# A change to a kernel

A Trainium2 kernel in raw Bass. Each change is traced through the code before it is run; then its result is given, and at the end why.

## The reference

~~~python
import numpy as np
import jax
import jax.numpy as jnp
def _softmax(x, axis=-1):
    return jax.nn.softmax(x, axis=axis)
def _gelu(x):
    return jax.nn.gelu(x, approximate=True)
def _silu(x):
    return jax.nn.silu(x)
def _sigmoid(x):
    return jax.nn.sigmoid(x)
def _layernorm(x, axis=-1, eps=1e-05):
    m = jnp.mean(x, axis=axis, keepdims=True)
    v = jnp.var(x, axis=axis, keepdims=True)
    return (x - m) / jnp.sqrt(v + eps)
def _scatter_add(tgt, idx, src, axis=0):
    return tgt.at[idx].add(src)
def _segment_sum(src, seg, n):
    return jax.ops.segment_sum(src, seg, n)
kernel_name = 'mk_gnn_resnorm_d1_gnn_r8_99b27d'
def setup_inputs(seed: int=0):
    np.random.seed(seed)
    _w = jnp.asarray
    def _rec_inputs():
        import jax
        import jax.numpy as jnp
        _gk = jax.random.key(seed)
        x = -0.0003713 + 1 * jax.random.normal(jax.random.fold_in(_gk, 1), (6250, 128), jnp.float32)
        _s = jax.random.randint(jax.random.fold_in(_gk, 2), (100000,), 0, 6250, jnp.int32)
        _d = jax.random.randint(jax.random.fold_in(_gk, 3), (100000,), 0, 6250, jnp.int32)
        _loop = jnp.arange(6250, dtype=jnp.int32)
        src = jnp.concatenate([_s, _d, _loop])
        dst = jnp.concatenate([_d, _s, _loop])
        _o = jnp.argsort(dst, stable=True)
        src = src[_o]
        dst = dst[_o]
        edge_attr_128 = 5.93493e-05 + 1.00006 * jax.random.normal(jax.random.fold_in(_gk, 11), (206250, 128), jnp.float32)
        return (x, src, dst, edge_attr_128)
    x, src, dst, edge_attr_128 = _rec_inputs()
    def _L0_gnn_setup():
        import jax, jax.numpy as jnp
        import numpy as np
        N_NODES = 12500
        N_EDGES = 75000
        HIDDEN = 128
        key = jax.random.key(seed)
        ks = jax.random.split(key, 12)
        s = 0.05
        x = jax.random.normal(ks[0], (N_NODES, HIDDEN), dtype=jnp.float32)
        edge_index = jax.random.randint(ks[1], (2, N_EDGES), 0, N_NODES, dtype=jnp.int64)
        edge_features = jax.random.normal(ks[2], (N_EDGES, HIDDEN), dtype=jnp.float32)
        global_feat = jax.random.normal(ks[3], (1, HIDDEN), dtype=jnp.float32)
        W_c = jax.random.normal(ks[4], (3 * HIDDEN, HIDDEN), dtype=jnp.float32) * s
        b_c = jnp.zeros((HIDDEN,), dtype=jnp.float32)
        W1 = jax.random.normal(ks[5], (HIDDEN, HIDDEN), dtype=jnp.float32) * s
        b1 = jnp.zeros((HIDDEN,), dtype=jnp.float32)
        W2 = jax.random.normal(ks[6], (HIDDEN, HIDDEN), dtype=jnp.float32) * s
        b2 = jnp.zeros((HIDDEN,), dtype=jnp.float32)
        W3 = jax.random.normal(ks[7], (HIDDEN, HIDDEN), dtype=jnp.float32) * s
        b3 = jnp.zeros((HIDDEN,), dtype=jnp.float32)
        return {'x': x, 'edge_index': edge_index, 'edge_features': edge_features, 'global_feat': global_feat, 'W_c': W_c, 'b_c': b_c, 'W1': W1, 'b1': b1, 'W2': W2, 'b2': b2, 'W3': W3, 'b3': b3}
    _L0_gnn_all = _L0_gnn_setup()
    _L0_gnn_in = {k: v for k, v in _L0_gnn_all.items() if k in ('global_feat', 'W_c', 'b_c', 'W1', 'b1', 'W2', 'b2', 'W3', 'b3')}
    del _L0_gnn_all
    return {'x': x, 'src': src, 'dst': dst, 'edge_attr_128': edge_attr_128, 'L0_gnn_global_feat': _L0_gnn_in['global_feat'], 'L0_gnn_W_c': _L0_gnn_in['W_c'], 'L0_gnn_b_c': _L0_gnn_in['b_c'], 'L0_gnn_W1': _L0_gnn_in['W1'], 'L0_gnn_b1': _L0_gnn_in['b1'], 'L0_gnn_W2': _L0_gnn_in['W2'], 'L0_gnn_b2': _L0_gnn_in['b2'], 'L0_gnn_W3': _L0_gnn_in['W3'], 'L0_gnn_b3': _L0_gnn_in['b3']}
def reference(x, src, dst, edge_attr_128, L0_gnn_global_feat, L0_gnn_W_c, L0_gnn_b_c, L0_gnn_W1, L0_gnn_b1, L0_gnn_W2, L0_gnn_b2, L0_gnn_W3, L0_gnn_b3):
    import jax
    import jax.numpy as jnp
    def _L0_gnn_ref(x, edge_index, edge_features, global_feat, W_c, b_c, W1, b1, W2, b2, W3, b3):
        import jax, jax.numpy as jnp
        import numpy as np
        N_NODES = 12500
        N_EDGES = 75000
        HIDDEN = 128
        n = x.shape[0]
        row = edge_index[0]
        edge_aggr = jnp.zeros((n, HIDDEN), dtype=x.dtype).at[row].add(edge_features)
        reps = n // global_feat.shape[0]
        global_expand = jnp.repeat(global_feat, reps, axis=0)
        combined = jnp.concatenate([x, edge_aggr, global_expand], axis=-1) @ W_c + b_c
        h = jax.nn.softplus(combined @ W1 + b1)
        h = jax.nn.softplus(h @ W2 + b2)
        return h @ W3 + b3
    edge_index = jnp.stack([src, dst])
    x = _layernorm(x + _L0_gnn_ref(x, edge_index, edge_attr_128, L0_gnn_global_feat, L0_gnn_W_c, L0_gnn_b_c, L0_gnn_W1, L0_gnn_b1, L0_gnn_W2, L0_gnn_b2, L0_gnn_W3, L0_gnn_b3), axis=-1)
    return x
_drawn_inputs = setup_inputs
def setup_inputs(seed=0):
    import zlib
    import numpy as np
    out = dict(_drawn_inputs(seed))
    spreads = {'L0_gnn_b_c': (0.0, 0.8),
     'L0_gnn_b1': (0.0, 0.8),
     'L0_gnn_b2': (0.0, 0.303),
     'L0_gnn_b3': (0.0, 0.1)}
    factors = {}
    for name, (base, spread) in spreads.items():
        noise = np.random.default_rng([zlib.crc32(name.encode()), seed]).standard_normal(out[name].shape)
        drawn = base * np.exp(spread * noise) if base else spread * noise
        out[name] = jnp.asarray(drawn.astype(out[name].dtype))
    for name, factor in factors.items():
        out[name] = (out[name] * factor).astype(out[name].dtype)
    return out
~~~

## The kernel

This version passes the check below. Parts that the changes do not touch are left out, as marked.

~~~python
import concourse.bass as bass
from concourse import mybir
from contextlib import ExitStack
def gnn_bucketed_edge_sum_mlp_layernorm(nc, x, xT, src, feats, glob, W_c, b_c, W1, b1, W2, b2, W3, b3, out):
    fp32, f16, bf16, i32 = mybir.dt.float32, mybir.dt.float16, mybir.dt.bfloat16, mybir.dt.int32
    ALU = mybir.AluOpType
    ACT = mybir.ActivationFunctionType
    AX = mybir.AxisListType
    P = 128
    N, D = x.shape
    E = src.shape[0]
    TP = 128
    COLS = E // TP
    REST = E - COLS * TP
    TILES = COLS + 1
    ROWS = 3
    TPB = 2
    NBAT = TILES // TPB
# ... lines 19 to 25 stand in the diff
    XS = 4
# ... lines 27 to 50 stand in the diff
    with ctx:
        def sb(name, shape, dt=fp32):
            return ctx.enter_context(nc.sbuf_tensor(name, shape, dt))
        def sem(name):
            return ctx.enter_context(nc.semaphore(name))
        ident = sb("ident", [P, P + 1])
# ... lines 57 to 59 left out
        ones16 = sb("ones16", [P, P], f16)
        keys_k = sb("keys_k", [P, K], f16)
# ... lines 62 to 77 stand in the diff
        def carve(words, dt=fp32):
            a = arena[:, at[0]:at[0] + words]
            at[0] += words
            return a if dt == fp32 else a.bitcast(dt)
        ids_i = carve(TILES, i32)
        local1 = carve(TILES)
        key16 = carve(TILES // 2, f16)
# ... lines 85 to 110 stand in the diff
        reach = sb("reach", [P, 4, P], bf16)
# ... lines 112 to 121 stand in the diff
        w3 = sb("w3", [P, D])
# ... lines 123 to 146 left out
        logv = sb("logv", [P, 2, CH])
# ... lines 148 to 155 stand in the diff
        pads_set = sem("pads_set")
        iota_set = sem("iota_set")
        zeros_set = sem("zeros_set")
        consts_set = sem("consts_set")
        bucket_set = sem("bucket_set")
        masks_set = sem("masks_set")
        tables16_set = sem("tables16_set")
        shifted = sem("shifted")
        keys_made = sem("keys_made")
        local_a = sem("local_a")
# ... lines 166 to 196 stand in the diff
        locals_set = sem("locals_set")
# ... lines 198 to 207 left out
        index_ready = sem("index_ready")
# ... lines 209 to 214 stand in the diff
        weights_loaded = sem("weights_loaded")
        x_loaded = sem("x_loaded")
        xt_loaded = sem("xt_loaded")
        ones_set = sem("ones_set")
# ... lines 219 to 248 left out
        def wait(eng, s, value):
            if not isinstance(value, int) or value > 0:
                eng.wait_ge(s, value)
        def halves(a):
            return [a[:, h * HALF:(h + 1) * HALF] for h in range(2)]
# ... lines 254 to 257 left out
        def _(sp):
            sp.dma_start(ids_i[0:TP, 0:COLS], src_v).then_inc(ids_loaded, 16)
            sp.wait_ge(pads_set, 1)
            sp.dma_start(ids_i[0:REST, COLS:TILES], src[COLS * TP:E].rearrange("(p t) -> p t", t=1))\
              .then_inc(ids_loaded, 16)
            def load(c, s):
                sp.dma_start(feat[0:TP, s, :, 0:D], feats_v[:, bass.ds(c * (CB * TPB), CB * TPB), :])\
                  .then_inc(feats_loaded[s], 16)
# ... lines 266 to 276 stand in the diff
                    wait(sp, moved, (c + 1 - XS) * CB)
                    load(c, s)
            for s in range(XS, 2 * XS):
                sp.wait_ge(moved, (s + 1 - XS) * CB)
                load(s, s - XS)
            with sp.Fori(2, BODIES) as i:
                for s in range(XS):
                    sp.wait_ge(moved, i * BODY + (s + 1 - XS) * CB)
                    load(i * XS + s, s)
            for c in range(BODIES * XS, CHUNKS):
                sp.wait_ge(moved, (c + 1 - XS) * CB)
                if c < CHUNKS - 1:
                    load(c, c % XS)
# ... lines 290 to 299 stand in the diff
                sp.dma_start(xt[:, t0 * NP_:(t0 + nt) * NP_], xT[:, t0 * NP_:(t0 + nt) * NP_])\
                  .then_inc(xt_loaded, 16)
            with sp.Fori(1, STEPS // MS) as i:
                for m in range(MS):
                    sp.wait_ge(summed, i * MS + (m + 1 - MS))
                    load_members(i * MS + m, m)
            for c, (t0, nt) in enumerate(chunks):
                sp.wait_ge(normed, t0 + nt)
# ... lines 308 to 311 left out
            sp.wait_ge(out_sent, 32 * NCH)
        @block.gpsimd
        def _(pool):
            pool.iota(ids_i[:, COLS:TILES], [[0, 1]], base=K * P, channel_multiplier=0).then_inc(pads_set, 1)
            pool.iota(keys_k[:, :], [[1, K]], base=0, channel_multiplier=0,
                      allow_small_or_imprecise_dtypes=True).then_inc(iota_set, 1)
            pool.memset(sums[:, :], 0.0).then_inc(zeros_set, 1)
# ... lines 319 to 345 stand in the diff
                pool.wait_ge(rows_ready, g + 1)
# ... lines 347 to 353 stand in the diff
                    for b in range(CB):
                        scatter(i * BODY + (s * CB + b), i * XS + s, s, b)
            scatter_body(0)
            with pool.Fori(1, BODIES) as i:
                scatter_body(i)
# ... lines 359 to 365 stand in the diff
                pool.wait_ge(evicted, s + 1)
                wait(pool, added, s)
                pool.nop(nofuse=True)
                pool.tensor_tensor(into, into, staged[:, m % 4, :], ALU.add).then_inc(added, 1)
# ... lines 370 to 374 left out
            def normalise(c):
                t0, nt = chunks[c]
                pool.wait_ge(shift_ready, c + 1)
                for t in range(nt):
                    part = xn[:, (t0 + t) * D:(t0 + t + 1) * D]
# ... lines 380 to 384 left out
        def _(dve):
# ... lines 386 to 389 left out
            for h in range(2):
# ... lines 391 to 394 left out
                dve.tensor_copy(key16[0:TP, a:b], local1.bitcast(i32)[0:TP, a:b]).then_inc(keys_made, 1)
            def masks():
                dve.wait_ge(masks_set, 3)
                dve.wait_ge(ones_set, 5)
# ... lines 399 to 410 stand in the diff
                dve.tensor_scalar(of_bucket[0:TP, k % 3, :], key16[0:TP, :], float(k), None, ALU.is_equal)\
# ... lines 412 to 417 left out
            dve.tensor_scalar(local1[0:TP, :], key16[0:TP, :], float(-P), 1.0, ALU.mult, ALU.add).then_inc(local_a, 1)
            dve.wait_ge(local_a, 1)
# ... lines 420 to 506 stand in the diff
                dve.tensor_tensor(hotc[0:TP, s % 2, :, :, :].rearrange("p b t k -> p (b t) k")[:, 0:n, :],
                                  keys_k[0:TP, :].unsqueeze(1).to_broadcast([TP, n, K]),
# ... lines 509 to 521 left out
            def permutation(g, b, c, s):
                wait(dve, moved, g - 3)
                if b == 0:
                    dve.wait_ge(slot_made, c + 1)
                for t in range(TPB):
                    dve.tensor_scalar(perm[0:TP, b, t, :], slot_no[0:TP, :, :].rearrange("p r b -> p (r b)"),
                                      slot_f[0:TP, s % 2, b * TPB + t:b * TPB + t + 1], None, ALU.is_equal)\
# ... lines 529 to 535 stand in the diff
                dve.wait_ge(reach_used, c * CB + n)
                dve.tensor_reduce(index_f[0:SLOTS, s % 2, 0:n],
                                  ps[0:SLOTS, GOTO + s % 2, 0:n * 3].rearrange("p (b j) -> p b j", j=3),
                                  AX.X, ALU.add).then_inc(index_a, 1)
# ... lines 540 to 546 stand in the diff
            for g in range(4):
# ... lines 548 to 576 left out
            dve.tensor_tensor(x3, x3, b3all[0:NP_, :].unsqueeze(1).to_broadcast([NP_, NT, D]), ALU.add)\
               .then_inc(xb_ready, 1)
# ... lines 579 to 585 stand in the diff
            for m in range(MS):
# ... lines 587 to 595 left out
            def residual(c):
                t0, nt = chunks[c]
                part = xn[:, t0 * D:(t0 + nt) * D]
# ... lines 599 to 638 left out
        def _(act):
# ... lines 640 to 645 left out
            act.dma_start(b3row[:, :], b3.rearrange("(a k) -> a k", a=1)).then_inc(weights_loaded, 16)
# ... lines 647 to 663 stand in the diff
                if not isinstance(c, int):
# ... lines 665 to 667 left out
            def take_rows(g, b, c):
                act.wait_ge(moved, g + 1)
                wait(act, scattered[b], c * 16)
# ... lines 671 to 711 left out
            def guess_rstd(c):
# ... lines 713 to 716 left out
                wait(act, shift_ready, c - 1)
                act.activation(guess[0:NP_, c % 2, 0:nt], logv[0:NP_, c % 2, 0:nt], ACT.Exp, scale=-0.5)\
                   .then_inc(guess_ready, 1)
            def evict_sums(s, m):
# ... lines 721 to 731 stand in the diff
# ... lines 732 to 736 left out
        def _(pe):
            pe.wait_ge(bucket_set, 2)
# ... lines 739 to 784 stand in the diff
                pe.wait_ge(hot_made, c + 1)
                wait(pe, slot_made, c - 1)
# ... lines 787 to 793 left out
                for b in range(nb):
                    mm = pe.matmul(out_[:, b, :, :], boff1_16[0:K, bass.ds(c * CB + b, 1)].to_broadcast([K, TP]),
# ... lines 796 to 798 left out
            def move(g, b, c, s, turn):
# ... lines 800 to 805 left out
                pe.wait_ge(perm_made, g * TPB + TPB)
                for r in range(ROWS):
                    for t in range(TPB):
                        mm = pe.matmul(ps[0:SLOTS, MOVED + b, r * ROWF:(r + 1) * ROWF],
                                       perm[0:TP, b, t, r * SLOTS:(r + 1) * SLOTS], feat[0:TP, s, b * TPB + t, :], start=(t == 0), stop=(t == TPB - 1))
                mm.then_inc(moved, 1)
            def goto(g, b, c, s):
# ... lines 813 to 824 stand in the diff
            def work(g, b, c, s, turn):
# ... lines 826 to 846 left out
            for part in range(2):
                mm = pe.matmul(ps[:, 4, part * D:(part + 1) * D], wc[:, part, :], eye, start=True, stop=True)
# ... lines 849 to 852 left out
            for part in range(2):
                mm = pe.matmul(ps[:, 5, (2 + part) * D:(3 + part) * D], wcT[:, part, :], w1[:, :],
                               start=True, stop=True)
            mm.then_inc(folded, 1)
# ... lines 857 to 860 left out
# ... lines 861 to 870 stand in the diff
            with pe.Fori(1, STEPS // MS) as i:
# ... lines 872 to 923 left out
~~~

## The check

Each version is built for the chip and then run in the instruction-level simulator with its race detector on. The run must end, and the outputs must be finite and agree with the reference within bounds. A version can fail by a data race, a semaphore race, a deadlock, NaN or inf, wrong values, a read of memory that it has not written, or a refusal by the build. The simulator fills memory that was never written with NaN and refuses most reads of bytes that still belong to an earlier tile.

## Change 1, to the kernel above

~~~diff
--- before.py
+++ after.py
@@ -19,7 +19,6 @@
     SLOTS = 120
     K = -(-N // P)
     KS = K + 1
-    LASTROW = 64
     ROWF = D + 1
     BLK = ROWS * ROWF
     CB = 4
@@ -27,24 +26,37 @@
     BODY = CB * XS
     BODIES = (NBAT - 1) // BODY
     CHUNKS = -(-NBAT // CB)
-    HALF = NBAT // 2
-    assert NBAT * TPB == TILES and 2 * HALF == NBAT and HALF <= 512 and KS <= LASTROW and 2 * LASTROW == P
+    STREAMS = CB
+    JB = CHUNKS * STREAMS
+    HALF = JB // 2
+    GAP = ROWS
+    assert NBAT * TPB == TILES and NBAT - HALF <= HALF <= 512
     assert (TP * TPB + K * (ROWS - 1)) // ROWS <= SLOTS <= P and ROWS * ROWF <= 512
     THIRD = {2: 256, 3: 171}[ROWS]
     assert all((n + ROWS - 1) * THIRD >> 9 == -(-n // ROWS) for n in range(TP * TPB + 1))
     MS = 8
-    FULL = NBAT * SLOTS // P
-    SURE = -(-(NBAT * SLOTS - KS * (P - 1)) // P)
-    STEPS = -(-(KS + FULL) // MS) * MS
-    FULLS = STEPS - KS
-    FHALF = -(-FULLS // 2)
+    QR = 4
+    TROWS = QR * P
+    TSHIFT = 9
+    assert TROWS == 1 << TSHIFT
+    STEPS = -(-((E + K * (STREAMS * GAP + TROWS - 1)) // TROWS) // MS) * MS
+    SURE = -(-(E + K * STREAMS * GAP) // TROWS)
+    ZTILES = 12
+    SPARE = 512
+    ZROWS = 48
+    ZEROS = -(-(TROWS - 1 + GAP) // ZROWS)
+    DROWS = STEPS * TROWS + STREAMS * SPARE + ZEROS * ZROWS
+    UNIT = 3
+    RUNITS = ROWF // UNIT
+    assert ROWF % UNIT == 0 and SLOTS * ROWS + ROWS <= SPARE and DROWS * RUNITS < 1 << 24 and STEPS <= 512
     NP_ = 125
     NT = N // NP_
     assert NP_ * NT == N
     EPS = 1e-5
     feats_v = feats[0:COLS * TP, :].rearrange("(p t) f -> p t f", t=COLS)
     src_v = src[0:COLS * TP].rearrange("(p t) -> p t", t=COLS)
-    buckets = nc.dram_tensor("buckets", (STEPS * P, BLK), fp32, kind="Internal").ap()
+    buckets = nc.dram_tensor("buckets", (DROWS, ROWF), fp32, kind="Internal").ap()
+    units = buckets.rearrange("r (u w) -> (r u) w", w=UNIT)
     x_v = x.rearrange("(t p) f -> p t f", p=NP_)
     out_v = out.rearrange("(t p) f -> p t f", p=NP_)
     ctx = ExitStack()
@@ -62,16 +74,12 @@
         block_no = sb("block_no", [P, P], f16)
         slot_no = sb("slot_no", [P, ROWS, SLOTS], f16)
         node_no = sb("node_no", [P, P], f16)
-        tile_no = sb("tile_no", [P, FULLS], f16)
-        part_no = sb("part_no", [P, 1])
-        part_node = sb("part_node", [P, 1])
-        blocks_rest = sb("blocks_rest", [P, 1])
-        both16 = sb("both16", [P, 2, LASTROW], f16)
-        upper16 = sb("upper16", [P, 2, LASTROW], f16)
-        upper = sb("upper", [P, 2, LASTROW])
-        used16 = sb("used16", [P, KS], f16)
+        tile_no = sb("tile_no", [P, STEPS], f16)
+        part_row = sb("part_row", [P, 1])
+        gap_rows = sb("gap_rows", [P, 1])
+        zero_no = sb("zero_no", [P, ZEROS])
         differ = sb("differ", [P, KS])
-        arena_words = max(2 * TILES + TILES // 2 + XS * CB * TPB * ROWF + 4 * TPB * ROWS * SLOTS + 4 * BLK + 7 * NBAT + FULLS,
+        arena_words = max(2 * TILES + TILES // 2 + XS * CB * TPB * ROWF + 4 * TPB * ROWS * SLOTS + 4 * BLK + 6 * JB + STEPS,
                           N + 3 * 4 * 4 * NP_)
         arena = sb("arena", [P, arena_words + 64])
         at = [0]
@@ -85,26 +93,23 @@
         feat = carve(XS * CB * TPB * ROWF).rearrange("p (s t f) -> p s t f", s=XS, f=ROWF)
         perm = carve(4 * TPB * ROWS * SLOTS).rearrange("p (s t n) -> p s t n", s=4, t=TPB)
         rows = carve(4 * BLK).rearrange("p (s n) -> p s n", s=4)
-        border = carve(NBAT)
-        count_f = carve(NBAT)
-        before_f = carve(NBAT)
-        tmp_f = carve(NBAT)
-        tmp_i = carve(NBAT, i32)
-        whole16 = carve(NBAT // 2, f16)
-        boff16 = carve(NBAT // 2, f16)
-        boff1_16 = carve(NBAT // 2, f16)
-        infull16 = carve(NBAT // 2, f16)
-        starts16 = carve(-(-FULLS // 2), f16)[:, 0:FULLS]
+        border = carve(JB)
+        count_f = carve(JB)
+        incl_f = carve(JB)
+        tmp_f = carve(JB)
+        tmp_i = carve(JB, i32)
+        whole16 = carve(JB // 2, f16)
+        boff1_16 = carve(JB // 2, f16)
+        starts16 = carve(-(-STEPS // 2), f16)[:, 0:STEPS]
         assert at[0] <= arena_words + 64
-        goto3 = sb("goto3", [P, NBAT, 3], bf16)
+        goto3 = sb("goto3", [P, JB, 3], bf16)
         hotc = sb("hotc", [P, 2, CB, TPB, K], f16)
         of_bucket = sb("of_bucket", [P, 3, TILES], f16)
         to_bucket = sb("to_bucket", [P, 2 * K - 1], f16)
         small = sb("small", [P, 12])
         small_i = sb("small_i", [P, 2], i32)
-        small16 = sb("small16", [P, 2], f16)
-        goto_s = sb("goto_s", [P, 2])
-        goto_s3 = sb("goto_s3", [P, 3], bf16)
+        small16 = sb("small16", [P, 1], f16)
+        zero_at = sb("zero_at", [P, ZEROS + STREAMS - 1], i32)
         window = sb("window", [1, STEPS], i32)
         slot_f = sb("slot_f", [P, 2, CB * TPB])
         picked = sb("picked", [P, CB * TPB, K])
@@ -112,10 +117,11 @@
         index_f = sb("index_f", [P, 2, CB])
         index = sb("index", [P, XS, CB], i32)
         sums = sb("sums", [P, KS * P])
-        zero_src = sums[:, 0:10 * BLK]
-        members = sb("members", [P, MS, BLK])
-        mark = sb("mark", [P, 4, ROWS, P])
+        zero_src = sums[:, 0:ZROWS * ROWF]
+        members = sb("members", [P, MS, QR * ROWF])
+        mark = sb("mark", [P, 4, QR, P])
         staged = sb("staged", [P, 4, P])
+        apart = sb("apart", [P, 2, P])
         wc = sb("wc", [P, 3, D])
         w1 = sb("w1", [P, D])
         w2 = sb("w2", [P, D])
@@ -148,8 +154,7 @@
         guess = sb("guess", [P, 2, CH])
         newt = sb("newt", [P, 2, 3, CH])
         ps = ctx.enter_context(nc.psum_tensor("ps", [P, 8, 512], fp32))
-        CNT, BOFF, NEED, SMALL = 0, 2, 4, 6
-        BORDER, STEP, WINDOW = 0, 2, 4
+        CNT, BOFF, RISE, SMALL, WINDOW = 0, 2, 4, 6, 7
         MOVED, RANK, GOTO = 0, 4, 6
         LIN1, LIN2, LIN3 = 2, 4, 6
         ids_loaded = sem("ids_loaded")
@@ -166,31 +171,30 @@
         local_made = sem("local_made")
         hot_counts_made = sem("hot_counts_made")
         hot_counted = sem("hot_counted")
+        counts_a = sem("counts_a")
+        counts_b = sem("counts_b")
         thirds_a = sem("thirds_a")
         thirds_b = sem("thirds_b")
         whole_made = sem("whole_made")
         boff_done = sem("boff_done")
-        boff_made = sem("boff_made")
-        need_done = sem("need_done")
-        count_made = sem("count_made")
+        border_made = sem("border_made")
+        boff1_made = sem("boff1_made")
+        gaps_added = sem("gaps_added")
         scanned = sem("scanned")
-        before_made = sem("before_made")
-        small_dve = sem("small_dve")
-        full_made = sem("full_made")
+        tiles_a = sem("tiles_a")
+        tiles_made = sem("tiles_made")
         base_done = sem("base_done")
-        ends_made = sem("ends_made")
-        ends_moved = sem("ends_moved")
-        infull_a = sem("infull_a")
-        infull_made = sem("infull_made")
-        border_done = sem("border_done")
-        border_made = sem("border_made")
-        rise_made = sem("rise_made")
+        base_a = sem("base_a")
+        base_made = sem("base_made")
+        places_a = sem("places_a")
+        places_made = sem("places_made")
         rise_done = sem("rise_done")
         goto_a = sem("goto_a")
-        goto_made = sem("goto_made")
         starts_made = sem("starts_made")
         window_done = sem("window_done")
         window_made = sem("window_made")
+        zero_at_made = sem("zero_at_made")
+        spare_zeroed = sem("spare_zeroed")
         zeroed = sem("zeroed")
         feats_loaded = [sem(f"feats_loaded{s}") for s in range(XS)]
         rest_loaded = sem("rest_loaded")
@@ -209,6 +213,8 @@
         scattered = [sem(f"scattered{s}") for s in range(4)]
         members_loaded = [sem(f"members_loaded{s}") for s in range(MS)]
         marked = sem("marked")
+        apart_made = sem("apart_made")
+        last_marked = sem("last_marked")
         summed = sem("summed")
         evicted = sem("evicted")
         added = sem("added")
@@ -266,11 +272,10 @@
             for s in range(XS):
                 load(s, s)
             sp.wait_ge(zeros_set, 1)
-            for lo, hi in ((0, KS), (KS + SURE, STEPS)):
-                for t in range(lo, hi, 10):
-                    n = min(10, hi - t)
-                    sp.dma_start(buckets[t * P:(t + n) * P, :].rearrange("(p n) f -> p (n f)", p=P),
-                                 zero_src[:, 0:n * BLK]).then_inc(zeroed, 16)
+            for t in range(SURE, STEPS, ZTILES):
+                n = min(ZTILES, STEPS - t)
+                sp.dma_start(buckets[t * TROWS:(t + n) * TROWS, :].rearrange("(p r) f -> p (r f)", p=P),
+                             zero_src[:, 0:n * QR * ROWF]).then_inc(spare_zeroed, 16)
             def load_body(i, chunks_now):
                 for s in range(chunks_now):
                     c = i * XS + s
@@ -290,10 +295,12 @@
             s, n = c % XS, (NBAT - c * CB) * TPB - 1
             sp.dma_start(feat[0:REST, s, n, 0:D], feats[COLS * TP:E, :]).then_inc(rest_loaded, 16)
             sp.dma_start(feat[0:TP, s, 0:n, 0:D], feats_v[:, COLS - n:COLS, :]).then_inc(feats_loaded[s], 16)
-            for o in range(4):
-                sp.wait_ge(scattered[o], (NBAT - o + 3) // 4 * 16)
+            for o in range(STREAMS):
+                sp.wait_ge(scattered[o], (NBAT - o + STREAMS - 1) // STREAMS * 16)
             def load_members(s, m):
-                sp.dma_start(members[:, m, :], buckets[bass.ds(s * P, P), :]).then_inc(members_loaded[m], 16)
+                sp.dma_start(members[:, m, :],
+                             buckets[bass.ds(s * TROWS, TROWS), :].rearrange("(p r) f -> p (r f)", r=QR))\
+                  .then_inc(members_loaded[m], 16)
             for m in range(MS):
                 load_members(m, m)
             for t0, nt in chunks:
@@ -319,27 +326,34 @@
             pool.memset(ones16[:, :], 1.0).then_inc(ones_set, 1)
             pool.memset(ones[:, :], 1.0).then_inc(ones_set, 1)
             pool.memset(goto3[:, :, :], 0.0).then_inc(ones_set, 1)
-            pool.memset(upper16[:, :, :], 0.0).then_inc(ones_set, 1)
-            pool.memset(upper[:, :, :], 0.0).then_inc(ones_set, 1)
+            pool.memset(count_f[:, :], 0.0).then_inc(ones_set, 1)
+            pool.memset(tmp_f[:, :], 1.0).then_inc(ones_set, 1)
             pool.memset(tri[:, :], 1.0).then_inc(consts_set, 1)
             pool.memset(ident[:, :], 0.0).then_inc(consts_set, 1)
-            pool.memset(blocks_rest[:, :], 0.0).then_inc(consts_set, 1)
+            pool.memset(gap_rows[:, :], float(GAP)).then_inc(consts_set, 1)
             pool.wait_ge(consts_set, 3)
             pool.affine_select(out=tri[:, :], in_=tri[:, :], compare_op=ALU.is_gt, fill=0.0, base=0,
                                pattern=[[1, P]], channel_multiplier=-1).then_inc(masks_set, 1)
             pool.affine_select(out=ident[:, :], in_=ident[:, :], compare_op=ALU.not_equal, fill=1.0, base=-1,
                                pattern=[[1, P + 1]], channel_multiplier=-1).then_inc(masks_set, 1)
-            pool.affine_select(out=blocks_rest[:, :], in_=blocks_rest[:, :], compare_op=ALU.not_equal,
-                               fill=float(SLOTS), base=-K, pattern=[[0, 1]], channel_multiplier=1)\
+            pool.affine_select(out=gap_rows[:, :], in_=gap_rows[:, :], compare_op=ALU.not_equal,
+                               fill=float(SPARE), base=-K, pattern=[[0, 1]], channel_multiplier=1)\
                 .then_inc(masks_set, 1)
             for t, pattern, base, mult in (
                     (block_no[:, :], [[1, P]], 0, 0), (slot_no[:, :, :], [[1, ROWS], [ROWS, SLOTS]], 1, 0),
-                    (node_no[:, :], [[1, P]], 1, 0), (tile_no[:, :], [[1, FULLS]], 0, 0),
-                    (part_no[:, :], [[0, 1]], 0, 1), (part_node[:, :], [[0, 1]], 0, P),
-                    (window[:, 0:KS], [[P, KS]], 0, 0)):
+                    (node_no[:, :], [[1, P]], 1, 0), (tile_no[:, :], [[1, STEPS]], 0, 0),
+                    (part_row[:, :], [[0, 1]], 0, ROWS), (zero_no[:, :], [[ZROWS, ZEROS]], 0, 0)):
                 pool.iota(t, pattern, base=base, channel_multiplier=mult,
                           allow_small_or_imprecise_dtypes=True).then_inc(iota_set, 1)
-            pool.wait_ge(zeroed, 16 * (-(-KS // 10) + -(-(FULLS - SURE) // 10)))
+            pool.wait_ge(zeros_set, 1)
+            pool.wait_ge(spare_zeroed, 16 * -(-(STEPS - SURE) // ZTILES))
+            pool.wait_ge(zero_at_made, 2)
+            for z in range(ZEROS + STREAMS - 1):
+                n = (ZROWS if z < ZEROS else GAP) * ROWF
+                pool.indirect_dma_start(
+                    units, bass.IndirectOffsetOnAxis(ap=zero_at[0:K, z:z + 1], axis=0),
+                    zero_src[0:K, 0:n], None).then_inc(zeroed, 16)
+            pool.wait_ge(zeroed, 16 * (ZEROS + STREAMS - 1))
             def scatter(g, c, s, b):
                 if b == 0:
                     pool.wait_ge(index_ready, c + 1)
@@ -347,7 +361,7 @@
                 if not isinstance(g, int):
                     pool.nop(nofuse=True)
                 pool.indirect_dma_start(
-                    buckets, bass.IndirectOffsetOnAxis(ap=index[0:SLOTS, s, b:b + 1], axis=0),
+                    units, bass.IndirectOffsetOnAxis(ap=index[0:SLOTS, s, b:b + 1], axis=0),
                     rows[0:SLOTS, b, :], None).then_inc(scattered[b], 16)
             def scatter_body(i):
                 for s in range(XS):
@@ -359,7 +373,7 @@
             for g in range(BODIES * BODY, NBAT):
                 c = g // CB
                 scatter(g, c, c % XS, g % CB)
-            pool.wait_ge(window_made, 2)
+            pool.wait_ge(window_made, 1)
             def add_sums(s, m):
                 first = pool.value_load(window[0:1, bass.ds(s, 1)], min_val=0, max_val=(KS - 1) * P)
                 into = sums[:, bass.ds(first, P)]
@@ -399,12 +413,6 @@
                 eye = ident[:, 1:P + 1]
                 dve.tensor_copy(tri16[:, :], tri[:, :]).then_inc(tables16_set, 1)
                 dve.tensor_copy(ident16[:, :], eye).then_inc(tables16_set, 1)
-                dve.tensor_copy(both16[:, 0, :], eye[:, 0:LASTROW]).then_inc(tables16_set, 1)
-                dve.tensor_copy(both16[:, 1, :], eye[:, 0:LASTROW]).then_inc(tables16_set, 1)
-                dve.tensor_copy(upper16[:, 1, :], eye[:, 0:LASTROW]).then_inc(tables16_set, 1)
-                dve.tensor_copy(upper[:, 1, :], eye[:, 0:LASTROW]).then_inc(tables16_set, 1)
-                dve.tensor_copy(used16[:, 0:K], eye[:, 0:K]).then_inc(tables16_set, 1)
-                dve.memset(used16[:, K:KS], -1.0).then_inc(tables16_set, 1)
                 dve.tensor_tensor(differ[:, :], eye[:, 0:KS], ident[:, 0:KS], ALU.subtract).then_inc(tables16_set, 1)
             def mark_bucket(k):
                 wait(dve, hot_counted, k - 2)
@@ -420,87 +428,72 @@
             dve.tensor_tensor(local1[0:TP, :], local1[0:TP, :], ids_i[0:TP, :], ALU.add).then_inc(local_a, 1)
             dve.wait_ge(hot_counted, K)
             dve.wait_ge(iota_set, 1)
-            for h, part in enumerate(halves(tmp_i)):
-                dve.tensor_scalar(part[0:K, :], ps[0:K, CNT + h, 0:HALF], float(ROWS - 1), float(THIRD), ALU.add, ALU.mult)\
-                   .then_inc(thirds_a, 1)
-            dve.wait_ge(thirds_a, 2)
+            dve.wait_ge(ones_set, 5)
+            dve.tensor_copy(count_f[0:K, 0:HALF], ps[0:K, CNT, 0:HALF]).then_inc(counts_a, 1)
+            dve.wait_ge(counts_a, 1)
+            dve.wait_ge(counts_b, 1)
+            dve.tensor_scalar(tmp_i[0:K, :], count_f[0:K, :], float(ROWS - 1), float(THIRD), ALU.add, ALU.mult)\
+               .then_inc(thirds_a, 1)
+            dve.wait_ge(thirds_a, 1)
             dve.tensor_single_scalar(tmp_i[0:K, :], tmp_i[0:K, :], 9, ALU.logical_shift_right).then_inc(thirds_b, 1)
             dve.wait_ge(thirds_b, 1)
             dve.tensor_copy(whole16[0:K, :], tmp_i[0:K, :]).then_inc(whole_made, 1)
-            dve.wait_ge(need_done, 2)
-            for h, part in enumerate(halves(count_f)):
-                dve.tensor_scalar(part[0:KS, :], ps[0:KS, NEED + h, 0:HALF], blocks_rest[0:KS, :], None, ALU.add)\
-                   .then_inc(count_made, 1)
-            dve.wait_ge(count_made, 2)
-            dve.wait_ge(tables16_set, 9)
-            dve.memset(tmp_f[0:KS, :], 1.0).then_inc(scanned, 1)
-            dve.wait_ge(scanned, 1)
-            dve.tensor_tensor_scan(before_f[0:KS, :], tmp_f[0:KS, :], count_f[0:KS, :], 0.0, ALU.mult, ALU.add)\
-               .then_inc(scanned, 1)
-            dve.wait_ge(scanned, 2)
-            total = small[0:KS, 0:1]
-            dve.tensor_copy(small_i[0:KS, 0:1], before_f[0:KS, NBAT - 1:NBAT]).then_inc(small_dve, 1)
-            dve.wait_ge(small_dve, 1)
-            dve.tensor_single_scalar(small_i[0:KS, 0:1], small_i[0:KS, 0:1], 7, ALU.logical_shift_right)\
-               .then_inc(small_dve, 1)
-            dve.wait_ge(small_dve, 2)
-            dve.tensor_copy(small16[0:KS, 0:1], small_i[0:KS, 0:1]).then_inc(full_made, 1)
-            dve.tensor_scalar(small[0:KS, 1:2], small_i[0:KS, 0:1], float(P), None, ALU.mult).then_inc(full_made, 1)
-            dve.tensor_tensor(before_f[0:KS, :], before_f[0:KS, :], count_f[0:KS, :], ALU.subtract)\
-               .then_inc(before_made, 1)
-            dve.wait_ge(before_made, 1)
-            dve.wait_ge(full_made, 2)
-            dve.tensor_scalar(tmp_f[0:KS, :], before_f[0:KS, :], -1.0, small[0:KS, 1:2], ALU.mult, ALU.add)\
-               .then_inc(infull_a, 1)
-            dve.wait_ge(infull_a, 1)
-            dve.scalar_tensor_tensor(infull16[0:KS, :], tmp_f[0:KS, :], 0.0, count_f[0:KS, :], ALU.max, ALU.min)\
-               .then_inc(infull_made, 1)
-            dve.wait_ge(boff_made, 2)
-            dve.wait_ge(infull_made, 1)
-            dve.tensor_tensor(count_f[0:KS, :], before_f[0:KS, :], boff16[0:KS, :], ALU.subtract).then_inc(rise_made, 1)
+            dve.wait_ge(masks_set, 3)
+            ends = count_f[0:KS, JB - STREAMS:JB]
+            dve.tensor_scalar(ends, ends, gap_rows[0:KS, :], None, ALU.add).then_inc(gaps_added, 1)
+            dve.wait_ge(gaps_added, 1)
+            by_list, incl_by_list = (a[0:KS, :].rearrange("p (c s) -> p s c", s=STREAMS) for a in (count_f, incl_f))
+            for o in range(STREAMS):
+                wait(dve, scanned, o)
+                dve.tensor_tensor_scan(incl_by_list[:, o, :], tmp_f[0:KS, 0:CHUNKS], by_list[:, o, :],
+                                       0.0 if o == 0 else incl_by_list[:, o - 1, CHUNKS - 1:CHUNKS],
+                                       ALU.mult, ALU.add).then_inc(scanned, 1)
+            dve.wait_ge(scanned, STREAMS)
+            dve.tensor_scalar(small_i[0:KS, 0:1], incl_f[0:KS, JB - 1:JB], float(TROWS - 1), None, ALU.add)\
+               .then_inc(tiles_a, 1)
+            dve.wait_ge(tiles_a, 1)
+            dve.tensor_single_scalar(small_i[0:KS, 0:1], small_i[0:KS, 0:1], TSHIFT, ALU.logical_shift_right)\
+               .then_inc(tiles_a, 1)
+            dve.wait_ge(tiles_a, 2)
+            dve.tensor_copy(small16[0:KS, 0:1], small_i[0:KS, 0:1]).then_inc(tiles_made, 1)
             dve.wait_ge(base_done, 1)
-            dve.tensor_copy(small[0:KS, 2:3], ps[0:KS, SMALL, 0:1]).then_inc(small_dve, 1)
-            dve.wait_ge(small_dve, 3)
-            dve.tensor_scalar(small[0:KS, 3:4], small[0:KS, 2:3], float(P), float(KS * P), ALU.mult, ALU.add)\
-               .then_inc(ends_made, 1)
-            dve.wait_ge(iota_set, 8)
-            dve.tensor_tensor(small[0:KS, 4:5], part_node[0:KS, :], small[0:KS, 1:2], ALU.subtract).then_inc(ends_made, 1)
-            dve.wait_ge(ends_made, 2)
-            dve.tensor_tensor(small[0:KS, 5:6], small[0:KS, 4:5], small[0:KS, 3:4], ALU.subtract).then_inc(ends_made, 1)
-            dve.tensor_scalar(starts16[0:KS, :], tile_no[0:KS, :], small[0:KS, 2:3], None, ALU.is_ge)\
+            dve.tensor_copy(small[0:KS, 0:1], ps[0:KS, SMALL, 0:1]).then_inc(base_a, 1)
+            dve.tensor_scalar(small[0:KS, 1:2], ps[0:KS, SMALL, 0:1], float(TROWS), None, ALU.mult).then_inc(base_made, 1)
+            dve.tensor_scalar(small[0:KS, 2:3], ps[0:KS, SMALL, 0:1], float(TROWS), float(-GAP), ALU.mult, ALU.add)\
+               .then_inc(base_made, 1)
+            dve.wait_ge(base_made, 2)
+            dve.scalar_tensor_tensor(tmp_f[0:KS, :], incl_f[0:KS, :], small[0:KS, 1:2], count_f[0:KS, :],
+                                     ALU.add, ALU.subtract).then_inc(places_a, 1)
+            dve.tensor_tensor(small[0:KS, 3:4], small[0:KS, 2:3], incl_f[0:KS, JB - 1:JB], ALU.add).then_inc(base_made, 1)
+            dve.wait_ge(iota_set, 7)
+            dve.wait_ge(base_made, 3)
+            dve.tensor_scalar(zero_at[0:K, 0:ZEROS], zero_no[0:K, :], small[0:K, 3:4], float(RUNITS), ALU.add, ALU.mult)\
+               .then_inc(zero_at_made, 1)
+            dve.tensor_scalar(zero_at[0:K, ZEROS:ZEROS + STREAMS - 1], incl_f[0:K, JB - STREAMS:JB - 1],
+                              small[0:K, 2:3], float(RUNITS), ALU.add, ALU.mult).then_inc(zero_at_made, 1)
+            dve.wait_ge(places_a, 1)
+            dve.wait_ge(border_made, 2)
+            dve.scalar_tensor_tensor(count_f[0:KS, :], border[0:KS, :], float(-ROWS), tmp_f[0:KS, :],
+                                     ALU.mult, ALU.add).then_inc(places_made, 1)
+            dve.wait_ge(base_a, 1)
+            dve.tensor_scalar(starts16[0:KS, :], tile_no[0:KS, :], small[0:KS, 0:1], None, ALU.is_ge)\
                .then_inc(starts_made, 1)
-            dve.wait_ge(ends_moved, 2)
-            dve.tensor_tensor(small[0:KS, 6:7], small[0:KS, 3:4], ps[0:KS, SMALL, 1:2], ALU.subtract)\
-               .then_inc(small_dve, 1)
-            dve.tensor_copy(goto_s[:, 0:1], ps[:, SMALL, 2:3]).then_inc(small_dve, 1)
-            dve.wait_ge(small_dve, 5)
-            def three_parts(into, value, rest):
-                dve.tensor_copy(into[0], value).then_inc(goto_a, 1)
-                n = three_parts.n
-                dve.wait_ge(goto_a, n + 1)
-                dve.tensor_tensor(rest, value, into[0], ALU.subtract).then_inc(goto_a, 1)
-                dve.wait_ge(goto_a, n + 2)
-                dve.tensor_copy(into[1], rest).then_inc(goto_a, 1)
-                dve.wait_ge(goto_a, n + 3)
-                dve.tensor_tensor(into[2], rest, into[1], ALU.subtract).then_inc(goto_a, 1)
-                three_parts.n += 4
-            three_parts.n = 0
-            three_parts([goto_s3[:, j:j + 1] for j in range(3)], goto_s[:, 0:1], goto_s[:, 1:2])
-            dve.wait_ge(goto_a, 4)
-            dve.tensor_copy(goto3[LASTROW:P, :, :], goto_s3[LASTROW:P, :].unsqueeze(1).to_broadcast([LASTROW, NBAT, 3]))\
-               .then_inc(goto_made, 1)
-            dve.wait_ge(rise_done, 2)
-            for h, part in enumerate(halves(tmp_f)):
-                dve.tensor_scalar(part[0:KS, :], ps[0:KS, STEP + h, 0:HALF], small[0:KS, 6:7], None, ALU.add)\
-                   .then_inc(small_dve, 1)
-            dve.wait_ge(small_dve, 7)
-            three_parts([goto3[0:KS, :, j] for j in range(3)], tmp_f[0:KS, :], before_f[0:KS, :])
+            for h in range(2):
+                rise = ps[0:KS, RISE + h, 0:HALF]
+                rest = halves(tmp_f)[h][0:KS, :]
+                hi, mid, lo = (goto3[0:KS, h * HALF:(h + 1) * HALF, j] for j in range(3))
+                dve.wait_ge(rise_done, h + 1)
+                dve.tensor_copy(hi, rise).then_inc(goto_a, 1)
+                dve.wait_ge(goto_a, 4 * h + 1)
+                dve.tensor_tensor(rest, rise, hi, ALU.subtract).then_inc(goto_a, 1)
+                dve.wait_ge(goto_a, 4 * h + 2)
+                dve.tensor_copy(mid, rest).then_inc(goto_a, 1)
+                dve.wait_ge(goto_a, 4 * h + 3)
+                dve.tensor_tensor(lo, rest, mid, ALU.subtract).then_inc(goto_a, 1)
             dve.wait_ge(goto_a, 8)
-            dve.wait_ge(window_done, 2)
-            for h in range(2):
-                a, b = h * FHALF, min(FULLS, (h + 1) * FHALF)
-                dve.tensor_scalar(window[:, KS + a:KS + b], ps[0:1, WINDOW + h, 0:b - a], -1.0, float(P),
-                                  ALU.add, ALU.mult).then_inc(window_made, 1)
+            dve.wait_ge(window_done, 1)
+            dve.tensor_scalar(window[:, :], ps[0:1, WINDOW, 0:STEPS], -1.0, float(P), ALU.add, ALU.mult)\
+               .then_inc(window_made, 1)
             def hot(c, s):
                 n = TPB * (CB if not isinstance(c, int) else chunk_batches(c))
                 wait(dve, slot_made, c - 1)
@@ -529,7 +522,8 @@
                        .then_inc(perm_made, 1)
             def reached(g, b):
                 wait(dve, reach_used, g - 3)
-                dve.tensor_scalar(reach[:, b, 0:SLOTS], block_no[:, 0:SLOTS], border[:, bass.ds(g, 1)], None, ALU.is_ge)\
+                dve.tensor_scalar(reach[0:KS, b, 0:SLOTS], block_no[0:KS, 0:SLOTS], border[0:KS, bass.ds(g, 1)], None,
+                                  ALU.is_ge)\
                    .then_inc(reach_made, 1)
             def indices(c, s):
                 n = CB if not isinstance(c, int) else chunk_batches(c)
@@ -540,7 +534,8 @@
                 for o in range(4):
                     wait(dve, scattered[o], (c - XS + 1) * 16)
                 dve.wait_ge(index_a, c + 1)
-                dve.tensor_scalar(index[0:SLOTS, s, 0:n], index_f[0:SLOTS, s % 2, 0:n], part_no[0:SLOTS, :], None, ALU.add)\
+                dve.tensor_scalar(index[0:SLOTS, s, 0:n], index_f[0:SLOTS, s % 2, 0:n], part_row[0:SLOTS, :], float(RUNITS),
+                                  ALU.add, ALU.mult)\
                    .then_inc(index_ready, 1)
             dve.wait_ge(border_made, 2)
             hot(0, 0)
@@ -579,7 +574,7 @@
             def mark_nodes(s, m, turn):
                 dve.wait_ge(members_loaded[m], turn * 16 + 16)
                 wait(dve, summed, s - 3)
-                for r in range(ROWS):
+                for r in range(QR - 1):
                     last = dve.tensor_scalar(mark[:, m % 4, r, :], node_no[:, :],
                                              members[:, m, r * ROWF + D:(r + 1) * ROWF], None, ALU.is_equal)
                 last.then_inc(marked, 1)
@@ -647,17 +642,15 @@
             xn_v = xn[:, :].rearrange("p (t f) -> p t f", f=D)
             for a, b in ((0, 112), (112, NP_)):
                 act.dma_start(xn_v[a:b, :, :], x_v[a:b, :, :]).then_inc(x_loaded, 16)
-            for n, into in enumerate((boff16, boff1_16)):
-                for h, part in enumerate(halves(into)):
-                    act.wait_ge(boff_done, h + 1)
-                    if n == 0:
-                        act.activation(part[0:KS, :], ps[0:KS, BOFF + h, 0:HALF], ACT.Copy).then_inc(boff_made, 1)
-                    else:
-                        act.activation(part[0:KS, :], ps[0:KS, BOFF + h, 0:HALF], ACT.Identity, scale=float(ROWS),
-                                       bias=1.0).then_inc(boff_made, 1)
+            act.wait_ge(hot_counted, K)
+            act.wait_ge(ones_set, 5)
+            act.activation(count_f[0:K, HALF:NBAT], ps[0:K, CNT + 1, 0:NBAT - HALF], ACT.Copy).then_inc(counts_b, 1)
             for h, part in enumerate(halves(border)):
-                act.wait_ge(border_done, h + 1)
-                act.activation(part[:, :], ps[:, BORDER + h, 0:HALF], ACT.Copy).then_inc(border_made, 1)
+                act.wait_ge(boff_done, h + 1)
+                act.activation(part[0:KS, :], ps[0:KS, BOFF + h, 0:HALF], ACT.Copy).then_inc(border_made, 1)
+            for h, part in enumerate(halves(boff1_16)):
+                act.activation(part[0:KS, :], ps[0:KS, BOFF + h, 0:HALF], ACT.Identity, scale=float(ROWS), bias=1.0)\
+                   .then_inc(boff1_made, 1)
             def set_locals(c, s):
                 wait(act, moved, (c + 1 - XS) * CB)
                 n = (CB if not isinstance(c, int) else chunk_batches(c)) * TPB
@@ -721,11 +714,35 @@
                 act.wait_ge(summed, s + 1)
                 wait(act, added, s - 3)
                 act.activation(staged[:, m % 4, :], ps[:, m, 0:P], ACT.Copy).then_inc(evicted, 1)
+            def last_apart(s, m, turn):
+                act.wait_ge(members_loaded[m], turn * 16 + 16)
+                wait(act, last_marked, s - 1)
+                act.activation(apart[:, m % 2, :], node_no[:, :], ACT.Abs, scale=-1.0,
+                               bias=members[:, m, QR * ROWF - 1:QR * ROWF]).then_inc(apart_made, 1)
+            def last_mark(s, m):
+                act.wait_ge(apart_made, s + 1)
+                wait(act, summed, s - 3)
+                act.activation(mark[:, m % 4, QR - 1, :], apart[:, m % 2, :], ACT.Relu, scale=-1.0, bias=1.0)\
+                   .then_inc(last_marked, 1)
+            def act_step(s, m, turn):
+                ends = isinstance(s, int)
+                if not ends or s + 3 < STEPS:
+                    last_apart(s + 3, (m + 3) % MS, turn + (m + 3) // MS)
+                if not ends or s + 2 < STEPS:
+                    last_mark(s + 2, (m + 2) % MS)
+                evict_sums(s, m)
+            last_apart(0, 0, 0)
+            last_mark(0, 0)
+            last_apart(1, 1, 0)
+            last_mark(1, 1)
+            last_apart(2, 2, 0)
             for m in range(MS):
-                evict_sums(m, m)
-            with act.Fori(1, STEPS // MS) as i:
+                act_step(m, m, 0)
+            with act.Fori(1, STEPS // MS - 1) as i:
                 for m in range(MS):
-                    evict_sums(i * MS + m, m)
+                    act_step(i * MS + m, m, i)
+            for m in range(MS):
+                act_step(STEPS - MS + m, m, STEPS // MS - 1)
             for step in range(NCH + 4):
                 if 0 <= step - 1 < NCH:
                     log1p_exp(0, step - 1)
@@ -739,46 +756,29 @@
             for k in range(K):
                 pe.wait_ge(hot_counts_made, k + 1)
                 for h in range(2):
+                    n = (HALF, NBAT - HALF)[h]
                     for t in range(TPB):
-                        mm = pe.matmul(ps[0:K, CNT + h, 0:HALF], to_bucket[0:TP, K - 1 - k:2 * K - 1 - k],
-                                       of_bucket[0:TP, k % 3, h * HALF * TPB:(h + 1) * HALF * TPB]
+                        mm = pe.matmul(ps[0:K, CNT + h, 0:n], to_bucket[0:TP, K - 1 - k:2 * K - 1 - k],
+                                       of_bucket[0:TP, k % 3, h * HALF * TPB:(h * HALF + n) * TPB]
                                        .rearrange("p (j t) -> p j t", t=TPB)[:, :, t],
                                        start=(k == 0 and t == 0), stop=(k == K - 1 and t == TPB - 1))
                 mm.then_inc(hot_counted, 1)
-            pe.wait_ge(tables16_set, 9)
+            pe.wait_ge(tables16_set, 3)
             pe.wait_ge(ones_set, 5)
             pe.wait_ge(whole_made, 1)
             for h, part in enumerate(halves(whole16)):
                 pe.matmul(ps[0:KS, BOFF + h, 0:HALF], tri16[0:K, 0:KS], part[0:K, :], start=True, stop=True)\
                   .then_inc(boff_done, 1)
-            for h, part in enumerate(halves(whole16)):
-                pe.matmul(ps[0:KS, NEED + h, 0:HALF], used16[0:K, :], part[0:K, :], start=True, stop=True)\
-                  .then_inc(need_done, 1)
-            pe.wait_ge(full_made, 1)
+            pe.wait_ge(tiles_made, 1)
             pe.matmul(ps[0:KS, SMALL, 0:1], tri16[0:KS, 0:KS], small16[0:KS, 0:1], start=True, stop=True)\
               .then_inc(base_done, 1)
-            pe.wait_ge(boff_made, 2)
-            pe.wait_ge(infull_made, 1)
-            for h in range(2):
-                pe.matmul(ps[:, BORDER + h, 0:HALF], both16[0:KS, :, :].rearrange("p a k -> p (a k)"),
-                          halves(boff16)[h][0:KS, :], start=True, stop=False)
-                pe.matmul(ps[:, BORDER + h, 0:HALF], upper16[0:KS, :, :].rearrange("p a k -> p (a k)"),
-                          halves(infull16)[h][0:KS, :], start=False, stop=True).then_inc(border_done, 1)
-            pe.wait_ge(boff_made, 4)
-            pe.wait_ge(rise_made, 1)
+            pe.wait_ge(places_made, 1)
             for h, part in enumerate(halves(count_f)):
-                pe.matmul(ps[0:KS, STEP + h, 0:HALF], differ[0:KS, :], part[0:KS, :], start=True, stop=True)\
+                pe.matmul(ps[0:KS, RISE + h, 0:HALF], differ[0:KS, :], part[0:KS, :], start=True, stop=True)\
                   .then_inc(rise_done, 1)
-            pe.wait_ge(ends_made, 3)
-            pe.matmul(ps[0:KS, SMALL, 1:2], ident[0:KS, 0:KS], small[0:KS, 4:5], start=True, stop=True)\
-              .then_inc(ends_moved, 1)
-            pe.matmul(ps[:, SMALL, 2:3], upper[0:KS, :, :].rearrange("p a k -> p (a k)"), small[0:KS, 5:6],
-                      start=True, stop=True).then_inc(ends_moved, 1)
             pe.wait_ge(starts_made, 1)
-            for h in range(2):
-                a, b = h * FHALF, min(FULLS, (h + 1) * FHALF)
-                pe.matmul(ps[0:1, WINDOW + h, 0:b - a], ones16[0:KS, 0:1], starts16[0:KS, a:b], start=True, stop=True)\
-                  .then_inc(window_done, 1)
+            pe.matmul(ps[0:1, WINDOW, 0:STEPS], ones16[0:KS, 0:1], starts16[0:KS, :], start=True, stop=True)\
+              .then_inc(window_done, 1)
             def rank(c, s):
                 nb = CB if not isinstance(c, int) else chunk_batches(c)
                 n = nb * TPB * K
@@ -813,12 +813,11 @@
                 if b == 0:
                     wait(pe, index_a, c - 1)
                 pe.wait_ge(reach_made, g + 1)
-                pe.matmul(ps[0:SLOTS, GOTO + s % 2, b * 3:(b + 1) * 3], reach[:, b, 0:SLOTS],
-                          goto3[:, bass.ds(g, 1), :].rearrange("p g j -> p (g j)"), start=True, stop=True)\
+                pe.matmul(ps[0:SLOTS, GOTO + s % 2, b * 3:(b + 1) * 3], reach[0:KS, b, 0:SLOTS],
+                          goto3[0:KS, bass.ds(g, 1), :].rearrange("p g j -> p (g j)"), start=True, stop=True)\
                   .then_inc(reach_used, 1)
             pe.wait_ge(goto_a, 8)
-            pe.wait_ge(goto_made, 1)
-            pe.wait_ge(border_made, 2)
+            pe.wait_ge(boff1_made, 2)
             rank(0, 0)
             for g in range(5):
                 goto(g, g % CB, g // CB, g // CB)
@@ -861,10 +860,11 @@
             pe.wait_ge(b3_ready, 1)
             def sum_members(s, m):
                 pe.wait_ge(marked, s + 1)
+                pe.wait_ge(last_marked, s + 1)
                 wait(pe, evicted, s + 1 - MS)
-                for r in range(ROWS):
+                for r in range(QR):
                     mm = pe.matmul(ps[:, m, 0:P], members[:, m, r * ROWF:r * ROWF + D], mark[:, m % 4, r, :],
-                                   start=(r == 0), stop=(r == ROWS - 1))
+                                   start=(r == 0), stop=(r == QR - 1))
                 mm.then_inc(summed, 1)
             for m in range(MS):
                 sum_members(m, m)
~~~

### Trace

1. Hunks in order.
   - Constants: `LASTROW`, `FULL*` go; `JB`, `GAP`, `QR`, `TROWS`, `ZEROS`, `DROWS`, `units` come; `HALF`, `STEPS`, `SURE` change.
   - Tables: `part_row`, `gap_rows`, `zero_no` replace the node/upper tables; `tile_no` changes width.
   - Arena: `incl_f` added, widths become `JB`; `zero_at`, `apart` new; `members` and `mark` grow to `QR`.
   - PSUM: CNT 0-1, BOFF 2-3, RISE 4-5, SMALL 6, WINDOW 7.
   - Semaphores renamed.
   - sp: spare zeroing, 512-row member loads.
   - pool: memsets, masks, iotas, indirect zeroing, scatter through `units`.
   - DVE: masks, counts, scan, bases, places, rise parts, window, reach, indices, marks of three rows.
   - ACT: half the counts, `border`, `boff1_16`, fourth mark.
   - PE: count widths, fewer index matmuls, four-row sums.

2. Constants. N=6250 and E=206250 give COLS=1611, REST=42, TILES=1612, NBAT=806, K=49, KS=50, CHUNKS=202, JB=808, HALF=404. The assert reads 402<=404<=512. STEPS: (206250+49*523)//512=452, rounded to 456. SURE=ceil(206838/512)=404. ZEROS=ceil(514/48)=11. DROWS=236048, times 43 is 10150064, below 2^24.

3. Space. The arena is 4030+4128+2880+1548+4848+456=17890 words, against 18986 before (FULLS was 758). `members` grows 1032 words, `mark` 512, `apart` 256; the arena, `window`, `upper` and `tile_no` shrink by a similar amount. Growth is small.

4. Does `zero_src` fit and hold zeros? 48*129=6192 of 6400 columns of `sums`, memset before `zeros_set`. sp's DMAs at 404, 416, 428, 440, 452 make five increments; pool waits for 80. The last has n=4: 16 rows per partition, 2064 words, equal to `n * QR * ROWF`. `sums` is first changed after pool has waited for `zeroed` at 224, so those reads are over.

5. Semaphore totals.
   - `ones_set`: ones16, ones, goto3, count_f, tmp_f make 5.
   - `consts_set`: tri, ident, gap_rows make 3.
   - `iota_set`: keys_k plus six tables make 7, and DVE waits 7.
   - `tables16_set`: tri16, ident16, differ make 3, and PE waits 3.

6. Counts. PE fills 404 columns in bank 0 and 402 in bank 1, reading `of_bucket` columns 0:808 and 808:1612. DVE copies the first half, ACT the second; both wait `ones_set` 5, and DVE waits `counts_b`. Columns 806-807 and row 49 stay zero from the memset, so nothing unwritten enters the scan. For zero, (0+2)*171>>9 is 0.

7. Scan. `gaps_added` follows `thirds_a`, so the in-place add cannot disturb the thirds. Columns 804..807 get +3, row 49 gets +512. `by_list` turns column j=c*4+s into list s. Trip o=0 starts from 0.0; o=1 starts from column 804, after `wait(dve, scanned, 1)`; o=3 from column 806. Column 807 is therefore the total.

8. Bases. The tile count is (total+511)>>9, and `tri16` gives an exclusive prefix in bank 6. Place is base*512+incl-count, which for a column with the gap included still gives its start. `zero_at` columns 0-10 start at base+total-3 and cover 528 rows, where at most 514 are needed. Columns 11-13 clear the three inner gaps. Is every row of a read tile written? Tiles below 404 belong to real buckets and are filled by edges, gaps or tails; tiles 404-455 are also cleared by sp first. That closes the NaN question.

9. Can zero writes collide unordered? Pieces of one bucket are 48 rows apart and disjoint. Overrun into the next bucket is at most some tens of rows; its first gap lies roughly a thousand rows in, since a bucket holds about 4200 edges over four lists (the last about 3500). sp's zeroing is waited on before, and all scatters come after.

10. Scatter overlap: a block writes three rows and up to two may be padding, which the next batch of the same list overwrites. Is batch g+4 ordered after g? `wait(act, scattered[b], c * 16)` in `take_rows` precedes `rows_ready`, which pool awaits at `g + 1`. The Trainium skill's DMA page says two DMAs through one engine are not ordered and that the full semaphore count is what orders them; this chain supplies it. Streams lie apart by a three-row gap, so two padding rows cannot reach the next list. Unused slots go to row 49's area, 512 rows per stream, at most 360 rows used.

11. Index arithmetic. `differ` yields v[k]-v[k-1] with v=place-3*border; `reach` sums up to the slot's bucket; `part_row` adds 3*slot; times 43 gives units of three words. Exact below 2^24. Three bf16 parts carry the rises exactly. How the indirect DMA sizes each transfer with a three-wide destination is set by the builder, which the printed lines do not show; the natural reading is the source row.

12. PSUM reuse. `move` takes banks 0-3: PE waits `boff1_made` 2, after ACT's earlier reads on the same queue, and DVE's CNT read precedes `goto_a`. `rank` takes banks 4 and 5: `goto_a` 8 follows the RISE reads. Bank 7: does goto(4), which writes bank 7, race DVE's window read after `goto_a` 8? goto(4) waits `reach_made` 5, incremented by DVE instructions after the window read; the Trainium skill's PSUM page calls that queue strict FIFO. Closed.

13. Window. Counts 1..50 give 0..6272, equal to `max_val`. Pool waits `window_made` 1, the only increment. STEPS=456 fits the bank.

14. Fourth mark. ACT computes |id-node| then relu(1-that), 1 only on equality; id 0 gives 0. Column 515 is 3*129+128. `node_no` was made before the scatter, reached through `members_loaded`. Buffers: `apart` slot s%2 waits `last_marked` s-1; `mark` slot waits `summed` s-3; `members` reloads wait `summed`, which needs `last_marked`.

15. Deadlock by hand. Step 0: apart(3) waits `last_marked` 2, issued in the prologue; mark(2) waits `apart_made` 3, also issued; evict(0) waits `summed` 1, needing `last_marked` 1. First loop m=5: apart(8) waits members_loaded[0] at 32, whose load needs `summed` 1. Fori i=55, m=7: apart(450), in range. Last part m=4: apart(455); m=5 issues none. Evict(s) needs `added` s-3, which needs `evicted` s-3. No cycle.

16. The setup chain: DVE whole → PE boff → ACT border; DVE tiles → PE base → DVE zero_at → pool → scatter; places → PE rise → DVE goto → PE. Starts follow places on DVE, and PE waits in that order. No cycle. The key-conversion bounds (lines 391-394) are left out.

17. Forecast. No printed line gives a fault certain on any schedule. The riskiest access is the overlapping three-row scatter, closed by `wait(act, scattered[b], c * 16)`; the unit-wide indirect destination remains the residual doubt. A pass is expected.

Verdict before the run: it passes the check (chance of passing: 76 in 100).

### Result

The version passed the check. It also gave the right result on a Trainium2 chip.

## Why change 1 passed

A near version produced NaN or inf:

~~~text
NonfiniteError: buckets has 7095 nan elements, 10.7421875%
~~~

From that version to this one (the hunks that bear on the fault; 5 others are left out):

~~~diff
--- before.py
+++ after.py
@@ -41,4 +41,6 @@
     assert TROWS == 1 << TSHIFT
     STEPS = -(-((E + K * (STREAMS * GAP + TROWS - 1)) // TROWS) // MS) * MS
+    SURE = -(-(E + K * STREAMS * GAP) // TROWS)
+    ZTILES = 12
     SPARE = 512
     ZROWS = 48
@@ -192,4 +195,5 @@
         window_made = sem("window_made")
         zero_at_made = sem("zero_at_made")
+        spare_zeroed = sem("spare_zeroed")
         zeroed = sem("zeroed")
         feats_loaded = [sem(f"feats_loaded{s}") for s in range(XS)]
@@ -266,4 +272,9 @@
             for s in range(XS):
                 load(s, s)
+            sp.wait_ge(zeros_set, 1)
+            for t in range(SURE, STEPS, ZTILES):
+                n = min(ZTILES, STEPS - t)
+                sp.dma_start(buckets[t * TROWS:(t + n) * TROWS, :].rearrange("(p r) f -> p (r f)", p=P),
+                             zero_src[:, 0:n * QR * ROWF]).then_inc(spare_zeroed, 16)
             def load_body(i, chunks_now):
                 for s in range(chunks_now):
@@ -336,4 +347,5 @@
                           allow_small_or_imprecise_dtypes=True).then_inc(iota_set, 1)
             pool.wait_ge(zeros_set, 1)
+            pool.wait_ge(spare_zeroed, 16 * -(-(STEPS - SURE) // ZTILES))
             pool.wait_ge(zero_at_made, 2)
             for z in range(ZEROS + STREAMS - 1):
~~~

The easiest place to break is the Internal tensor `buckets`: `load_members` reads all STEPS = 456 tiles of 512 rows, whether anything filled them or not. Edges, gaps and the 528-row clear after each bucket cover the real buckets. Beyond them, in the spare area, a stream's unused slots touch at most 360 of its 512 rows.

`for t in range(SURE, STEPS, ZTILES)` clears tiles 404 to 455. Real buckets always occupy at least SURE = 404 tiles, because the sum of the rounded-up tile counts is at least 206838/512. Together the two cover every tile read. `pool.wait_ge(spare_zeroed, 16 * -(-(STEPS - SURE) // ZTILES))` orders that clear before the scatters.

The near version lacks both lines. Its message fits one member load: 7095 / 0.107421875 = 66048 = 512 × 129 elements, and 7095 / 129 = 55 rows never written. The read is likely the first spare tile, where 457 rows were covered; the message does not name the tile.

The deciding rule, that unwritten memory is NaN, is the check's statement. Its link to `buckets` is the message's. Five other hunks differ and are not printed; nothing in the message points away from `buckets`.

The trace in hindsight. The forecast was right. Step 8 decided it: "tiles 404-455 are also cleared by sp first" is what the near version lacks.

Step 9 is false: "Overrun into the next bucket is at most some tens of rows". The clear runs from total − 3 to total + 525, and the tile ends 0 to 511 rows past total, so the overrun is 14 to 525 rows. Its conclusion stands, since the first gap lies roughly a thousand rows in, and scatters come later.

Step 17 names the overlapping scatter as riskiest; the near run instead shows the spare tiles failing. Step 11 guessed at the transfer size of the three-wide destination, which the result settles. Step 10 leans on left-out lines around `rows_ready`, step 16 on lines 391-394.

To carry over. When a fixed-length loop reads a scratch DRAM tensor whose layout depends on the data, show that fills and clears together cover every row it reads, including tiles past the last real bucket, and that a wait orders the clears before the scatters.
